# A change to a kernel

A Trainium2 kernel in Tile. Each change is traced through the code before it is run; then its result is given, and at the end why.

## The inputs

From the reference program:

~~~python
kernel_name = 'mk_seq_postln_d1_jaxref_r4_00c25b'
~~~

The reference program's inputs, by name, type and shape:

~~~text
L0_attn_hidden_states: float32 [8, 1024, 256]
L0_attn_Wq: float32 [256, 256]
L0_attn_bq: float32 [256]
L0_attn_Wk: float32 [256, 256]
L0_attn_bk: float32 [256]
L0_attn_Wv: float32 [256, 256]
L0_attn_bv: float32 [256]
L0_attn_Wo: float32 [256, 256]
L0_attn_bo: float32 [256]
L0_attn_gru_const: float32 [1, 16, 1, 1]
L0_attn_gru_W: float32 [8, 16]
L0_attn_gru_b: float32 [8]
L0_attn_rel_embed: float32 [80, 16]
L0_ffn_Wr: float32 [8, 256]
L0_ffn_W1: float32 [8, 256, 1024]
L0_ffn_b1: float32 [8, 1024]
L0_ffn_W2: float32 [8, 1024, 256]
L0_ffn_b2: float32 [8, 256]
L0_ffn_fw1: float32 [256, 1024]
L0_ffn_fb1: float32 [1024]
L0_ffn_fw2: float32 [1024, 256]
L0_ffn_fb2: float32 [256]
~~~

## The kernel

This version passes the check below. Parts that the changes do not touch are left out, as marked.

~~~python
import math
from contextlib import ExitStack
import numpy as np
import concourse.bass as bass
import concourse.tile as tile
from concourse import mybir
from concourse.masks import make_identity
from concourse._compat import with_exitstack
F32 = mybir.dt.float32
BF16 = mybir.dt.bfloat16
I32 = mybir.dt.int32
F32R = mybir.dt.float32r
AF = mybir.ActivationFunctionType
ALU = mybir.AluOpType
AX = mybir.AxisListType
PSUM = bass.MemoryType.PSUM
DRAM = bass.MemoryType.DRAM
P = 128
H, D = 16, 16
NG, HG = 4, 4
E = H * D
NE, TOP_K = 8, 2
# ... lines 23 to 36 stand in the diff
FAR_AWAY = 1 << 20
FULL, GRAN = 3, 256
def bucket_of(rel):
    rel = np.asarray(rel, np.int32)
    nb = NBUCKET // 2
    exact = nb // 2
    dist = np.abs(rel)
    large = np.log(np.maximum(dist, 1).astype(np.float32) / np.float32(exact))
    large = large / np.float32(math.log(MAX_DIST / exact)) * np.float32(nb - exact)
    large = np.minimum((np.float32(exact) + large).astype(np.int32), nb - 1)
    return (rel > 0) * nb + np.where(dist < exact, dist, large)
# ... lines 48 to 52 left out
def tile_attention_moe(
    ctx: ExitStack,
    tc: tile.TileContext,
    x: bass.AP,
    wq: bass.AP,
    wk: bass.AP,
    wv: bass.AP,
# ... lines 60 to 77 left out
):
    nc = tc.nc
    B, N, _ = x.shape
    T = B * N
    NI = N // P
    NCH = N // CH
    IPC = CH // P
    NK = E // P
    NF = FF // P
    CAP = capacity(T)
# ... lines 88 to 91 left out
    keep = ctx.enter_context(tc.tile_pool(name="keep", bufs=1))
    dram = ctx.enter_context(tc.tile_pool(name="dram", bufs=1, space=DRAM))
    xd = dram.tile([ROWS, E + META], F32, name="xd")
    yd = dram.tile([FB0 + 1, E], F32, name="yd")
    ident = keep.tile([P, P], F32, name="ident")
# ... lines 97 to 101 left out
    def layernorm(ypool, ys, outs, tag):
        n = len(ys)
        mv = ypool.tile([P, n, 2], F32, tag=f"mv{tag}", name="mv")
        for t, y in enumerate(ys):
# ... lines 106 to 109 left out
        nc.vector.tensor_scalar(rstd, mv[:, :, 1], EPS, None, ALU.add)
        rs = ypool.tile([P, n], F32, tag=f"rs{tag}", name="rs")
        nc.gpsimd.tensor_tensor(rs, rstd, neghalf[:, :n], ALU.pow)
        for t, (y, o) in enumerate(zip(ys, outs)):
            nc.vector.tensor_scalar(
                o, y, mv[:, t, 0:1], rs[:, t : t + 1], ALU.subtract, ALU.mult
            )
    with ExitStack() as at:
        cst = at.enter_context(tc.tile_pool(name="cst", bufs=1))
        perb = at.enter_context(tc.tile_pool(name="perb", bufs=2))
        once = at.enter_context(tc.tile_pool(name="once", bufs=1))
# ... lines 121 to 127 stand in the diff
        STEPS = NI * NCH
        UNITS = B * UB
# ... lines 130 to 141 stand in the diff
        nc.sync.dma_start(
            out=gb_ld.rearrange("p g o -> p (g o)"), in_=gru_b.to_broadcast([P, 8])
        )
        gw_ld = cst.tile([P, 2, 4], F32, name="gw_ld")
        nc.sync.dma_start(out=gw_ld.rearrange("p g o -> p (g o)"), in_=gru_w)
        gc_sb = cst.tile([P, H], F32, name="gc_sb")
        nc.sync.dma_start(out=gc_sb, in_=gru_c.to_broadcast([P, H]))
        wq_sb = cst.tile([P, NK, E], F32, name="wq_sb")
        wk_sb = cst.tile([P, NK, E], F32, name="wk_sb")
        bq_sb = cst.tile([P, NK], F32, name="bq_sb")
        bk_sb = cst.tile([P, NK], F32, name="bk_sb")
        for sb, src in ((wk_sb, wk), (wq_sb, wq)):
            for k in range(NK):
                nc.scalar.dma_start(
                    out=sb[:, k, :].rearrange("p (h d) -> p h d", d=D),
                    in_=src[k * P : (k + 1) * P, :].rearrange("p (h w) -> p h w", w=32)[
                        :, :, :D
                    ],
                )
        for h in range(H):
            k, r = divmod(h * D, P)
            nc.scalar.dma_start(
                out=bk_sb[r : r + D, k : k + 1],
# ... lines 165 to 173 left out
        bo_sb = cst.tile([P, E], F32, name="bo_sb")
# ... lines 175 to 185 left out
        scale = 1.0 / math.sqrt(D)
# ... lines 187 to 190 left out
        gb = cst.tile([P, 2], F32, name="gb")
# ... lines 192 to 202 left out
        anti = cst.tile([P, P], F32, name="anti")
# ... lines 204 to 208 left out
        ones = cst.tile([P, P], F32, name="ones")
        nc.gpsimd.memset(ones, 1.0)
        later = cst.tile([P, P], F32, name="later")
        nc.gpsimd.memset(later, -1.0)
        nc.gpsimd.affine_select(
            out=later, in_=later, compare_op=ALU.is_gt, fill=0.0, base=0,
            pattern=[[-1, P]], channel_multiplier=1,
        )
        sel = cst.tile([4, 4, 32], F32, name="sel")
        nc.gpsimd.memset(sel, 0.0)
        nc.gpsimd.affine_select(
            out=sel, in_=sel, compare_op=ALU.not_equal, fill=1.0, base=0,
            pattern=[[-1, 4], [0, 32]], channel_multiplier=1,
        )
        rank = cst.tile([P, NE], F32, name="rank")
        nc.gpsimd.iota(
            rank, pattern=[[-1, NE]], base=NE, channel_multiplier=0,
            allow_small_or_imprecise_dtypes=True,
        )
        number = cst.tile([P, NI], F32, name="number")
        nc.gpsimd.iota(
            number, pattern=[[P, NI]], base=0, channel_multiplier=1,
# ... lines 231 to 237 stand in the diff
        nc.vector.tensor_copy(embT, pe[:H, :NBUCKET])
        strip = work.tile([H, STRIP], F32, tag="bias", name="strip")
        buckets = bucket_of(np.arange(STRIP) - EDGE)
        cuts = [0, *(np.flatnonzero(np.diff(buckets)) + 1), STRIP]
        for lo, hi in zip(cuts[:-1], cuts[1:]):
            bk = int(buckets[lo])
            nc.vector.tensor_copy(
                strip[:, int(lo) : int(hi)],
                embT[:, bk : bk + 1].to_broadcast([H, int(hi - lo)]),
            )
        back = work.tile([H, STRIP], F32, tag="bias", name="back")
        for lo, hi in zip(cuts[:-1], cuts[1:]):
            bk = int(buckets[lo])
            nc.vector.tensor_copy(
                back[:, STRIP - int(hi) : STRIP - int(lo)],
                embT[:, bk : bk + 1].to_broadcast([H, int(hi - lo)]),
            )
        nc.sync.dma_start(out=stripd, in_=back)
        blocks = dram.tile([H, P, WIN], F32, name="blocks")
# ... lines 257 to 276 stand in the diff
                "(p r c) -> p r c", p=P, c=E
            )
            r = flat.shape[1]
# ... lines 280 to 285 stand in the diff
        for t in QS:
            nc.gpsimd.tensor_copy(t[R_FAR:], pattern[R_FAR:R_ALL])
        for h in range(HP):
            for part in range(2):
                r = R_FAR + part * NI
                nc.sync.dma_start(out=pattern[r : r + NI, h, :], in_=kcr[:NI, :])
            nc.sync.dma_start(out=pattern[R_SHIFT:R_ALL, h, :], in_=kcr[8:9, :])
        for t in KS:
            nc.gpsimd.tensor_copy(t[R_FAR:], pattern[R_FAR:R_ALL])
        incl = [cst.tile([P, NE + 1, NI], F32, name=f"incl{i}") for i in range(2)]
# ... lines 296 to 298 left out
        at.enter_context(tc.manual_schedule())
        def clearing():
            for rows in (xd[:, :], yd[1:, :]):
                per, width = rows.shape[0] // P, rows.shape[1]
                spread = rows.rearrange("(p n) e -> p n e", p=P)
                for lo in range(0, per, 4):
                    n = min(4, per - lo)
                    nc.sync.dma_start(
                        out=spread[:, lo : lo + n, :],
                        in_=zero[:, :, :width].to_broadcast([P, n, width]),
                    )
                    yield
# ... lines 311 to 330 stand in the diff
                for tt in range(2):
                    for k in range(NK):
                        nc.tensor.matmul(
                            pg[:, tt, :],
                            xT[:, k, (t + tt) * P : (t + tt + 1) * P],
                            wg[:, k].rearrange("p h g -> p (h g)"),
                            start=(k == 0),
                            stop=(k == NK - 1),
                        )
                nc.vector.tensor_tensor(
                    z[:, t : t + 2].rearrange("p t h g -> p (t h) g"),
                    pg.rearrange("p t (h g) -> p (t h) g", g=2),
                    gb.unsqueeze(1).to_broadcast([P, 2 * H, 2]),
                    ALU.add,
# ... lines 345 to 443 stand in the diff
            for j in range(0, NI, 2):
                pv = bank("pv")
                pvv = pv.rearrange("p (j e) -> p j e", j=2)
                for jj in range(2):
                    for k in range(NK):
                        nc.tensor.matmul(
                            pvv[:, jj, :],
                            xT[:, k, (j + jj) * P : (j + jj + 1) * P],
                            wv_sb[:, k, :],
                            start=(k == 0),
                            stop=(k == NK - 1),
                        )
                for jj in range(2):
                    nc.vector.tensor_tensor(
                        v[:, j + jj, :, 0:D],
                        pvv[:, jj, :].rearrange("p (h d) -> p h d", h=H),
                        bv_sb.rearrange("p (h d) -> p h d", h=H),
# ... lines 461 to 466 stand in the diff
                po = bank("po")
                pov = po.rearrange("p (t e) -> p t e", t=2)
                for tt in range(2):
                    for k in range(NK):
                        nc.tensor.matmul(
                            pov[:, tt, :],
# ... lines 473 to 475 left out
                            stop=(k == NK - 1),
                        )
                nc.vector.tensor_tensor(
                    xt[:, t : t + 2, :E], xt[:, t : t + 2, :E], pov, ALU.add
                )
                yield
            mv = rt.tile([P, NI, 2], F32, tag="mva", name="mva")
            for t in range(NI):
                st = rt.tile([P, 6], F32, tag="sta", name="sta")
                nc.vector.bn_stats(st, xt[:, t, :E])
                nc.vector.bn_aggr(mv[:, t, :], st)
                if t % 2:
                    yield
            rstd = rt.tile([P, NI], F32, tag="rstda", name="rstda")
# ... lines 490 to 502 left out
            for t in range(0, NI, 2):
# ... lines 504 to 510 left out
                x1T = rt.tile([P, 2, NK, P], F32, tag="x1T", name="x1T")
# ... lines 512 to 522 left out
            def small(tag, *shape):
                return rt.tile([P, *shape], F32, tag=tag, name=f"{tag}{b}")
# ... lines 525 to 539 left out
            for k in range(TOP_K):
# ... lines 541 to 545 left out
                first = small(f"first{k}", NI)
# ... lines 547 to 605 left out
            for k in range(TOP_K):
                nc.vector.tensor_tensor(oh[k], oh[k], place, ALU.mult)
                s = small(f"s{k}", NI)
                nc.vector.tensor_reduce(s, oh[k], AX.X, ALU.add)
                diff = small(f"diff{k}", NI)
                nc.vector.tensor_tensor(diff, fbrow, s, ALU.subtract)
                nc.vector.tensor_tensor(diff, diff, fell, ALU.mult)
                nc.vector.tensor_tensor(s, s, diff, ALU.add)
                nc.vector.tensor_copy(slot_i[k][:, ts], s)
                nc.vector.tensor_scalar(xt[:, :, M_PL + k], s, 1.0, None, ALU.add)
                nc.vector.tensor_tensor(top[k], top[k], both, ALU.mult)
                nc.vector.tensor_tensor(xt[:, :, M_W + k], top[k], stay, ALU.mult)
                yield
            nc.vector.tensor_tensor(xt[:, :, M_W], xt[:, :, M_W], fell, ALU.add)
            nc.vector.tensor_scalar(
                xt[:, :, M_TOK], number, float(b * N), None, ALU.add
            )
            yield
            for t in range(NI):
                col = b * NI + t
                for k in range(TOP_K):
                    nc.gpsimd.indirect_dma_start(
                        out=xd[:, :],
                        out_offset=bass.IndirectOffsetOnAxis(
                            ap=slot_i[k][:, col : col + 1], axis=0
                        ),
# ... lines 632 to 642 stand in the diff
                nc.sync.dma_start(
# ... lines 644 to 649 stand in the diff
                    in_=fd[b % 2][:, :, hp * HP : (hp + 1) * HP, :].rearrange(
# ... lines 651 to 713 stand in the diff
                for a in range(0, 6, 2):
                    dgb[a] = diagonal(0, a // 2)
# ... lines 716 to 755 stand in the diff
            )
        def stack_shift(u):
            nc.scalar.copy(QS[u % 3][R_SHIFT:R_ALL], STG[R_SHIFT:R_ALL])
# ... lines 759 to 777 stand in the diff
                    me.gb[j][:, :, off : off + hi - lo],
                    ALU.add,
                )
            pr = work.tile([P, HP, CH], F32, tag="pr", name=f"pr{u}_{j}", bufs=3)
            nc.scalar.activation(pr, sc, AF.Exp)
            me.pr = (me.pr if c else []) + [pr]
        def products(u, j, prs):
            b, hp = divmod(u, UB)
            for c in range(NCH):
                for h in range(HP):
                    r = (c * HP + h) * 32
                    nc.tensor.matmul(
                        o_acc[r : r + D + 1, :],
                        batches[b].v[:, j, hp * HP + h, :],
# ... lines 792 to 795 left out
        def finish(u, stage):
            b, hp = divmod(u, UB)
            me = units[u]
            if stage == 0:
                me.osb = work.tile([P, CH], F32, tag="osb", name=f"osb{u}", bufs=1)
                nc.scalar.copy(me.osb, o_acc)
                me.sums = rt.tile([P, 4 * CH // P], F32, tag="sums", name=f"sums{u}")
# ... lines 803 to 809 left out
            elif stage == 1:
                nc.vector.reciprocal(me.sums, me.sums)
                me.recs = rt.tile([4, CH], F32, tag="recs", name=f"recs{u}")
                for r in range(4):
                    nc.sync.dma_start(
                        out=me.recs[r : r + 1, :].rearrange("o (p n) -> o p n", p=32),
                        in_=me.sums[r * 32 : (r + 1) * 32, :],
                    )
            else:
                pb = bank("pb")
                nc.tensor.matmul(
                    pb, sel.rearrange("p h m -> p (h m)"), me.recs, start=True, stop=True
                )
                nc.vector.tensor_tensor(me.osb, me.osb, pb, ALU.mult)
                if hp == 0:
                    batches[b].oD = once.tile([P, NK, N], F32, tag="oD", name=f"oD{b}")
                oD = batches[b].oD
                k, r0 = divmod(hp * HP * D, P)
                for c in range(NCH):
                    for h in range(HP):
                        r = (c * HP + h) * 32
                        nc.sync.dma_start(
                            out=oD[r0 + h * D : r0 + (h + 1) * D, k, c * CH : (c + 1) * CH],
                            in_=me.osb[r : r + D, :],
                        )
# ... lines 835 to 841 stand in the diff
        clear = clearing()
        for u in range(2):
            for which in range(2):
# ... lines 845 to 852 stand in the diff
                stack_shift(0)
        run_out(first)
# ... lines 855 to 900 stand in the diff
            if u and s == 2:
                finish(u - 1, 1)
# ... lines 903 to 909 stand in the diff
        tok = ex.enter_context(tc.tile_pool(name="tok", bufs=4))
        hid = ex.enter_context(tc.tile_pool(name="hid", bufs=2))
        sm = ex.enter_context(tc.tile_pool(name="sm", bufs=3))
        ps_t = ex.enter_context(tc.tile_pool(name="ps_t", bufs=2, space=PSUM))
        ps_h = ex.enter_context(tc.tile_pool(name="ps_h", bufs=4, space=PSUM))
        ps_y = ex.enter_context(tc.tile_pool(name="ps_y", bufs=2, space=PSUM))
        b1_sb = wpool.tile([P, NE + 1, NF], F32, name="b1_sb", bufs=1)
        nc.sync.dma_start(out=b1_sb, in_=b1)
        place1 = wpool.tile([P, IPC], F32, name="place1", bufs=1)
        nc.gpsimd.iota(
            place1, pattern=[[P, IPC]], base=1, channel_multiplier=1,
            allow_small_or_imprecise_dtypes=True,
        )
        of = out.rearrange("b n e -> (b n) e")
        def load_rows(row, size, tag="xs", bufs=3):
            xs = tok.tile(
                [P, size // P, E + META], F32, tag=tag, name=f"xs{row}", bufs=bufs
            )
            nc.sync.dma_start(
                out=xs,
                in_=xd[row : row + size, :].rearrange("(t p) e -> p t e", p=P),
            )
            return xs
        def chunk(e, row, size, xs, w1_sb, w2_sb, b2_sb):
            n = size // P
            xsT = hid.tile([P, NK, CH], F32, tag="xsT", name=f"xsT{row}")
            for k in range(NK):
                pt = ps_t.tile([P, CH], F32, tag="pt", name=f"pt{row}_{k}")
# ... lines 938 to 945 left out
            for k in range(TOP_K):
                end = small(f"end{k}")
# ... lines 948 to 957 left out
            end = ends[0]
            if e < NE:
                end = small("end")
                nc.vector.tensor_tensor(end, ends[0], ends[1], ALU.add)
            dst = small("dst")
# ... lines 963 to 993 left out
            for f in range(NF):
# ... lines 995 to 1003 left out
                nc.scalar.activation(
                    hT[:, f, :size], ph[:, :size], AF.Gelu, bias=b1_sb[:, e, f : f + 1],
                    scale=1.0,
# ... lines 1007 to 1009 left out
                py = ps_y.tile([P, E], F32, tag="py", name=f"py{row}_{t}")
# ... lines 1011 to 1057 left out
        rest = CAP - FULL * CH
        ws = expert_weights(0)
        xs = load_rows(0, CH)
        for e in range(NE):
            count = nc.values_load(counts[0:1, e : e + 1])
            for c in range(FULL):
                if c < FULL - 1:
                    then = load_rows(e * CAP + (c + 1) * CH, CH)
                else:
                    then = load_rows(e * CAP + FULL * CH, rest, "xr", 1)
                    first = load_rows((e + 1) * CAP, CH)
# ... lines 1069 to 1082 left out
def laid_out(inputs):
# ... lines 1084 to 1103 left out
    laid = {
# ... lines 1105 to 1113 left out
        "gru_w": np.tile(i["gru_W"].T, (P // D, 1)),
# ... lines 1115 to 1127 left out
def kernel(**inputs):
# ... lines 1129 to 1133 left out
    args = [
        nc.dram_tensor(name, a.shape, mybir.dt.from_np(a.dtype), kind="ExternalInput").ap()
# ... lines 1136 to 1138 left out
    args.append(nc.dram_tensor("out_0_dram", shape, F32, kind="ExternalOutput").ap())
# ... lines 1140 to 1143 left out
~~~

## The check

Each version is built for the chip and then run in the instruction-level simulator with its race detector on. The run must end, and the outputs must be finite and agree with the reference within bounds. A version can fail by a data race, a semaphore race, a deadlock, NaN or inf, wrong values, a read of memory that it has not written, or a refusal by the build. The simulator fills memory that was never written with NaN and refuses most reads of bytes that still belong to an earlier tile. Tile gives a tile its slot at its first write; tiles of one tag take their slots in the order in which the code first writes them, while other ready work may be reordered; a deadlock over slots is found when the kernel is built. The race detector takes semaphore waits and drains, with what follows from them, as order. Queue order serves between TensorE's matmuls and transposes, except in the row-tile case below; on another engine it does not order a compute instruction's write after an earlier compute instruction's read, whatever the distance. It also counts as data races, when nothing orders them, two engines on one PSUM bank and 32-partition quadrant, reads included; two matmuls from different row tiles of one tiling mode into one bank and quadrant; and two Pool instructions in which different Q7 cores both read or both write the same 16 partitions, the cores being counted from each operand's start partition. A wait on an engine's compute instruction covers its earlier compute instructions. Most reads of SBUF or PSUM bytes last written under another tensor's name are refused, padding included.

## Change 1, to the kernel above

~~~diff
--- before.py
+++ after.py
@@ -23,14 +23,18 @@
 FF = 1024
 NBUCKET, MAX_DIST = 80, 200
 CH = 512
+REACH = 192
 NEAR = 2
 EDGE = (NEAR + 1) * P - 1
 STRIP = 2 * EDGE + 2
-WIN = (2 * NEAR + 1) * P
+WIN = P + 2 * REACH
+HALF = P // 2
+MWIN = (2 * NEAR + 1) * P - HALF
 FAR_ROW, SHIFT_ROW = D, D + 8
 R_FAR, R_SHIFT, R_ALL = 4 * D, 96, 97
 HP = 2
-LEAD = 20
+LEAD = 21
+SHIFT_AT = -(LEAD - 1) % 16
 EPS = 1e-5
 META = 5
 M_TOK, M_PL, M_W = E, E + 1, E + 3
@@ -121,7 +125,7 @@
         work = at.enter_context(tc.tile_pool(name="work", bufs=2))
         rt = at.enter_context(tc.tile_pool(name="rt", bufs=1))
         ps_s = at.enter_context(tc.tile_pool(name="ps_s", bufs=2, space=PSUM))
-        ps_m = at.enter_context(tc.tile_pool(name="ps_m", bufs=2, space=PSUM))
+        ps_m = at.enter_context(tc.tile_pool(name="ps_m", bufs=1, space=PSUM))
         ps_x = at.enter_context(tc.tile_pool(name="ps_x", bufs=1, space=PSUM))
         ps_o = at.enter_context(tc.tile_pool(name="ps_o", bufs=1, space=PSUM))
         UB = H // HP
@@ -130,12 +134,21 @@
         def bank(name):
             return ps_x.tile([P, CH], F32, tag="bank", name=name)
         def load_x(b):
-            xt = perb.tile([P, NI, E + META], F32, tag="xt", name=f"xt{b}")
+            xt = once.tile([P, NI, E + META], F32, tag="xt", name=f"xt{b}")
             nc.sync.dma_start(
                 out=xt[:, :, :E], in_=x[b].rearrange("(t p) e -> p t e", p=P)
             )
-            return xt
-        xt_first = load_x(0)
+            batches[b].xt = xt
+        def load_piece(b, n):
+            xp = work.tile([P, 2, E], F32, tag="xp", name=f"xp{b}_{n}")
+            nc.sync.dma_start(
+                out=xp,
+                in_=x[b, n * 2 * P : (n + 1) * 2 * P, :].rearrange(
+                    "(t p) e -> p t e", p=P
+                ),
+            )
+            return xp
+        first_pieces = [load_piece(0, n) for n in range(2)]
         emb = work.tile([NBUCKET, H], F32, tag="osb", name="emb", bufs=1)
         nc.sync.dma_start(out=emb, in_=rel)
         gb_ld = cst.tile([P, 2, 4], F32, name="gb_ld")
@@ -231,7 +244,7 @@
             allow_small_or_imprecise_dtypes=True,
         )
         stripd = dram.tile([H, STRIP], F32, name="stripd")
-        stripb = dram.tile([H, STRIP], BF16, name="stripb")
+        stripb = dram.tile([2, H, STRIP], BF16, name="stripb")
         pe = bank("pe")
         nc.tensor.transpose(pe[:H, :NBUCKET], emb, ident[:NBUCKET, :NBUCKET])
         embT = cst.tile([H, NBUCKET], F32, name="embT")
@@ -257,20 +270,32 @@
         sd = stripd[:, :]
         nc.sync.dma_start(
             out=blocks,
-            in_=bass.AP(sd.tensor, sd.offset + P, [[STRIP, H], [-1, P], [1, WIN]]),
+            in_=bass.AP(
+                sd.tensor, sd.offset + EDGE + 1 - REACH, [[STRIP, H], [-1, P], [1, WIN]]
+            ),
         )
-        strip16 = work.tile([H, STRIP], BF16, tag="biasb", name="strip16")
-        nc.vector.tensor_copy(strip16, strip)
-        nc.sync.dma_start(out=stripb, in_=strip16)
-        far = bucket_of(np.arange(NEAR * P + 1, N))
-        farn = bucket_of(-np.arange(NEAR * P + 1, N))
+        strip16 = work.tile([H, 2, STRIP], BF16, tag="biasb", name="strip16")
+        nc.vector.memset(strip16, 0.0)
+        nc.vector.tensor_copy(strip16[:, 0, : STRIP - HALF], strip[:, HALF:])
+        nc.vector.tensor_tensor(
+            strip16[:, 1, : STRIP - HALF], strip[:, : STRIP - HALF], strip[:, HALF:],
+            ALU.subtract,
+        )
+        nc.sync.dma_start(out=stripb.rearrange("a h u -> h a u"), in_=strip16)
+        far = bucket_of(np.arange(REACH + 1, N))
+        farn = bucket_of(-np.arange(REACH + 1, N))
         assert len(set(far)) == 1 and len(set(farn)) == 1
-        far_bk = (int(farn[0]), int(far[0]))
+        farb = cst.tile([P, 2, H], F32, name="farb")
+        for side, bk in enumerate((int(farn[0]), int(far[0]))):
+            nc.sync.dma_start(
+                out=farb[:, side, :], in_=rel[bk : bk + 1, :].to_broadcast([P, H])
+            )
         zero = cst.tile([P, 1, E + META], F32, name="zero")
         nc.gpsimd.memset(zero, 0.0)
         gd = [dram.tile([H, N], F32, name=f"gd{i}") for i in range(2)]
         qd = [dram.tile([2, E, N], F32, name=f"qd{i}") for i in range(2)]
         kd = [dram.tile([2, E, N], F32, name=f"kd{i}") for i in range(2)]
+        dd = [dram.tile([2, E, N // 2], F32, name=f"dd{i}") for i in range(2)]
         fd = [dram.tile([2, NI, H, N], F32, name=f"fd{i}") for i in range(2)]
         for t in fd:
             flat = t.rearrange("a j h n -> (a j h n)").rearrange(
@@ -280,6 +305,7 @@
             nc.sync.dma_start(out=flat, in_=zero[:, :, :E].to_broadcast([P, r, E]))
         QS = [cst.tile([R_ALL, HP, N], F32R, name=f"qs{i}") for i in range(3)]
         KS = [cst.tile([R_ALL, HP, N], F32R, name=f"ks{i}") for i in range(3)]
+        KD = [cst.tile([4 * D, HP, N // 2], F32R, name=f"ks_d{i}") for i in range(2)]
         STG = cst.tile([P, HP, N], F32, name="stage")
         pattern = STG
         nc.gpsimd.memset(pattern[R_FAR:], 0.0)
@@ -311,20 +337,24 @@
             nc.sync.dma_start(out=yd[0:1, :], in_=zero[0:1, 0, :E])
         class Batch:
             pass
-        def prologue(b, xt, me):
-            me.xt = xt
+        def prologue(b, pieces):
+            me = batches[b]
             xT = once.tile([P, NK, N], F32, tag="xT", name=f"xT{b}")
-            for k in range(NK):
-                for c in range(NCH):
-                    pt = bank("pt")
-                    for i in range(IPC):
+            for n in range(NI // 2):
+                pt = bank("pt")
+                ptv = pt.rearrange("p (k t n) -> p k t n", k=NK, t=2)
+                for k in range(NK):
+                    for t in range(2):
                         nc.tensor.transpose(
-                            pt[:, i * P : (i + 1) * P],
-                            xt[:, c * IPC + i, k * P : (k + 1) * P],
-                            ident,
+                            ptv[:, k, t, :], pieces[n][:, t, k * P : (k + 1) * P], ident
                         )
-                    nc.scalar.copy(xT[:, k, c * CH : (c + 1) * CH], pt)
-                    yield
+                nc.scalar.copy(
+                    xT[:, :, n * 2 * P : (n + 1) * 2 * P],
+                    pt.rearrange("p (k n) -> p k n", k=NK),
+                )
+                if n + 2 < NI // 2:
+                    pieces.append(load_piece(b, n + 2))
+                yield
             z = work.tile([P, NI, H, 2], F32, tag="z", name="z", bufs=1)
             for t in range(0, NI, 2):
                 pg = bank("pg")[:, : 4 * H].rearrange("p (t m) -> p t m", t=2)
@@ -345,99 +375,105 @@
                 )
                 yield
             z = z.rearrange("p t h g -> p (t h) g")
-            nc.gpsimd.tensor_tensor(
-                xt[:, :, :E], xt[:, :, :E], bo_sb.unsqueeze(1).to_broadcast([P, NI, E]),
-                ALU.add,
-            )
-            yield
             nc.scalar.activation(z, z, AF.Tanh, scale=0.5)
             yield
             nc.vector.tensor_scalar(z, z, 0.5, 0.5, ALU.mult, ALU.add)
-            g = rt.tile([P, NI, H], F32, tag="g", name="g")
+            g3 = rt.tile([P, NI, 3, H], F32, tag="g", name="g")
+            g = g3[:, :, 0, :]
+            za, zb = (z[:, :, i].rearrange("p (t h) -> p t h", t=NI) for i in range(2))
             nc.vector.tensor_tensor(
-                g,
-                z[:, :, 1].rearrange("p (t h) -> p t h", t=NI),
-                gc_sb.unsqueeze(1).to_broadcast([P, NI, H]),
-                ALU.mult,
-            )
-            gf = g.rearrange("p t h -> p (t h)")
-            nc.vector.scalar_tensor_tensor(gf, gf, 1.0, z[:, :, 0], ALU.subtract, ALU.mult)
-            nc.vector.tensor_scalar(gf, gf, 2.0, None, ALU.add)
+                g, zb, gc_sb.unsqueeze(1).to_broadcast([P, NI, H]), ALU.mult
+            )
+            nc.vector.scalar_tensor_tensor(g, g, 1.0, za, ALU.subtract, ALU.mult)
+            nc.vector.tensor_scalar(g, g, 2.0, None, ALU.add)
+            for side in range(2):
+                nc.vector.tensor_tensor(
+                    g3[:, :, 1 + side, :], g,
+                    farb[:, side, :].unsqueeze(1).to_broadcast([P, NI, H]), ALU.mult,
+                )
             yield
             pr = bank("pr")
-            nc.tensor.matmul(pr[:, : NI * H], anti, gf, start=True, stop=True)
+            nc.tensor.matmul(
+                pr[:, : NI * H].rearrange("p (t h) -> p t h", t=NI), anti, g,
+                start=True, stop=True,
+            )
             me.grev = rt.tile([P, NI, H], F32, tag="grev", name="grev", bufs=2)
             nc.vector.tensor_copy(me.grev.rearrange("p t h -> p (t h)"), pr[:, : NI * H])
             yield
             for c in range(NCH):
-                pt = bank("pgt")
+                pt = bank("pgt")[: 3 * H, :]
                 for i in range(IPC):
                     nc.tensor.transpose(
-                        pt[:H, i * P : (i + 1) * P], g[:, c * IPC + i, :], ident
-                    )
-                gT = work.tile([H, CH], F32, tag="qk", name="gT")
-                nc.scalar.copy(gT, pt[:H, :])
-                nc.sync.dma_start(out=gd[b % 2][:, c * CH : (c + 1) * CH], in_=gT)
-                fs = []
-                for side, bk in enumerate(far_bk):
-                    f = rt.tile([H, CH], F32, tag=("far", "x1T")[side], name="far")
-                    nc.scalar.activation(
-                        f, pt[:H, :], AF.Identity, scale=embT[:, bk : bk + 1]
-                    )
-                    fs.append(f)
-                yield
-                for side, f in enumerate(fs):
-                    parts = [
-                        work.tile([H, CH], F32, tag=f"part{i}", name="part")
-                        for i in range(2)
-                    ]
-                    nc.gpsimd.tensor_copy(parts[0].bitcast(F32R), f)
-                    nc.gpsimd.tensor_tensor(
-                        parts[1].bitcast(F32R), f, parts[0], ALU.subtract
-                    )
-                    for i in range(2):
+                        pt[:, i * P : (i + 1) * P],
+                        g3[:, c * IPC + i].rearrange("p s h -> p (s h)"),
+                        ident,
+                    )
+                gT = work.tile([3 * H, CH], F32, tag="qk", name="gT")
+                nc.scalar.copy(gT, pt)
+                part = work.tile([3 * H, CH], F32, tag="part", name="part")
+                nc.vector.tensor_copy(part.bitcast(F32R), pt)
+                rest = rt.tile([3 * H, CH], F32, tag="rest", name="rest")
+                nc.vector.tensor_tensor(rest.bitcast(F32R), pt, part, ALU.subtract)
+                nc.sync.dma_start(out=gd[b % 2][:, c * CH : (c + 1) * CH], in_=gT[:H, :])
+                for i, half in enumerate((part, rest)):
+                    for side in range(2):
                         for j in range(NI):
-                            lo, hi = ((j + NEAR + 1) * P, N) if side == 0 else (
-                                0, (j - NEAR) * P
+                            lo, hi = ((j + 1) * P + REACH, N) if side == 0 else (
+                                0, j * P - REACH
                             )
                             lo, hi = max(lo, c * CH), min(hi, (c + 1) * CH)
                             if lo < hi:
                                 nc.sync.dma_start(
                                     out=fd[b % 2][i, j, :, lo:hi],
-                                    in_=parts[i][:, lo - c * CH : hi - c * CH],
+                                    in_=half[
+                                        (1 + side) * H : (2 + side) * H,
+                                        lo - c * CH : hi - c * CH,
+                                    ],
                                 )
-                    yield
-            for m in range(NK):
+                yield
+            def halves(m):
                 for w_sb, b_sb, dst in ((wk_sb, bk_sb, kd), (wq_sb, bq_sb, qd)):
                     for c in range(NCH):
                         cs = slice(c * CH, (c + 1) * CH)
+                        ms = slice(m * P, (m + 1) * P)
                         pq = bank("pq")
                         for k in range(NK):
                             nc.tensor.matmul(
-                                pq,
-                                w_sb[:, k, m * P : (m + 1) * P],
-                                xT[:, k, cs],
-                                start=(k == 0),
-                                stop=(k == NK - 1),
+                                pq, w_sb[:, k, ms], xT[:, k, cs],
+                                start=(k == 0), stop=(k == NK - 1),
                             )
                         t = work.tile([P, CH], F32, tag="qk", name="qk")
                         nc.scalar.activation(
                             t, pq, AF.Identity, bias=b_sb[:, m : m + 1], scale=1.0
                         )
-                        parts = [
-                            work.tile([P, CH], F32, tag=f"part{i}", name="part")
-                            for i in range(2)
-                        ]
-                        nc.gpsimd.tensor_copy(parts[0].bitcast(F32R), t)
-                        nc.gpsimd.tensor_tensor(
-                            parts[1].bitcast(F32R), t, parts[0], ALU.subtract
-                        )
-                        for i in range(2):
+                        if dst is kd:
+                            dif = rt.tile([P, 2, CH // 2], F32, tag="dif", name="dif")
+                            tv = t.rearrange("p (j a n) -> p j a n", a=2, n=HALF)
+                            nc.vector.tensor_tensor(
+                                dif[:, 1, :].rearrange("p (j n) -> p j n", n=HALF),
+                                tv[:, :, 0, :], tv[:, :, 1, :], ALU.subtract,
+                            )
+                            nc.vector.tensor_copy(
+                                dif[:, 0, :].bitcast(F32R), dif[:, 1, :]
+                            )
+                            nc.vector.tensor_tensor(
+                                dif[:, 1, :].bitcast(F32R), dif[:, 1, :], dif[:, 0, :],
+                                ALU.subtract,
+                            )
                             nc.sync.dma_start(
-                                out=dst[b % 2][i, m * P : (m + 1) * P, cs], in_=parts[i]
+                                out=dd[b % 2][
+                                    :, ms, c * (CH // 2) : (c + 1) * (CH // 2)
+                                ].rearrange("a r n -> r a n"),
+                                in_=dif,
                             )
-                        me.rows = m * P if c < NCH - 1 or dst is kd else (m + 1) * P
+                        part = work.tile([P, CH], F32, tag="part", name="part")
+                        nc.gpsimd.tensor_copy(part.bitcast(F32R), t)
+                        nc.gpsimd.tensor_tensor(t.bitcast(F32R), t, part, ALU.subtract)
+                        for i, half in enumerate((part, t)):
+                            nc.sync.dma_start(out=dst[b % 2][i, ms, cs], in_=half)
                         yield
+                me.rows = (m + 1) * P
+            yield from halves(0)
             v = perb.tile([P, NI, H, D + 1], F32, tag="v", name=f"v{b}")
             me.v = v
             nc.gpsimd.memset(v[:, :, :, D : D + 1], 1.0)
@@ -461,6 +497,13 @@
                         ALU.add,
                     )
                 yield
+            yield from halves(1)
+        def add_bias(b, t):
+            xt = batches[b].xt
+            nc.gpsimd.tensor_tensor(
+                xt[:, t : t + 2, :E], xt[:, t : t + 2, :E],
+                bo_sb.unsqueeze(1).to_broadcast([P, 2, E]), ALU.add,
+            )
         def epilogue(b, me):
             xt, oD = me.xt, me.oD
             for t in range(0, NI, 2):
@@ -632,11 +675,12 @@
                         in_=xt[:, t, :],
                         in_offset=None,
                     )
-                yield
+                    yield
         batches = [Batch() for _ in range(B)]
         units = [Batch() for _ in range(UNITS)]
         def load_unit(u, which):
             b, hp = divmod(u, UB)
+            assert batches[b].rows >= (hp + 1) * HP * D
             src, order = ((kd[b % 2], (0, 1, 0, 1)), (qd[b % 2], (0, 0, 1, 1)))[which]
             for r, part in enumerate(order):
                 rows = src[part, hp * HP * D : (hp + 1) * HP * D, :]
@@ -644,6 +688,12 @@
                     out=STG[r * D : (r + 1) * D, :, :],
                     in_=rows.rearrange("(h d) n -> d h n", d=D),
                 )
+                if not which:
+                    rows = dd[b % 2][part, hp * HP * D : (hp + 1) * HP * D, :]
+                    nc.sync.dma_start(
+                        out=STG[R_FAR + r * D : R_FAR + (r + 1) * D, :, : N // 2],
+                        in_=rows.rearrange("(h d) n -> d h n", d=D),
+                    )
             if which:
                 nc.sync.dma_start(
                     out=STG[R_FAR : R_FAR + 2 * NI, :, :],
@@ -651,63 +701,102 @@
                         "a j h n -> (a j) h n"
                     ),
                 )
-                biasb = work.tile([P, HP, WIN], BF16, tag="biasb", name=f"biasb{u}")
-                sd = stripb[:, :]
-                nc.sync.dma_start(
-                    out=biasb,
-                    in_=bass.AP(
-                        sd.tensor, sd.offset + hp * HP * STRIP,
-                        [[1, P], [STRIP, HP], [1, WIN]],
-                    ),
-                )
+                biasb = work.tile([P, HP * 2 * MWIN + HALF], BF16, tag="biasb", name=f"biasb{u}")
+                view = biasb[:, : HP * 2 * MWIN].rearrange(
+                    "p (h a u) -> p h a u", h=HP, a=2
+                )
+                sd = stripb[:, :, :]
+                for a in range(2):
+                    nc.sync.dma_start(
+                        out=view[:, :, a, :],
+                        in_=bass.AP(
+                            sd.tensor, sd.offset + (a * H + hp * HP) * STRIP,
+                            [[1, P], [STRIP, HP], [1, MWIN]],
+                        ),
+                    )
+                nc.gpsimd.memset(view[:HALF, :, :, :HALF], 0.0)
+                nc.gpsimd.memset(view[HALF:, :, :, MWIN - HALF :], 0.0)
                 units[u].biasb = biasb
         def stack(u, which):
             dst, n = ((KS, R_FAR), (QS, R_FAR + 2 * NI))[which]
             nc.gpsimd.tensor_copy(dst[u % 3][:n], STG[:n])
+            if not which:
+                nc.gpsimd.tensor_copy(KD[u % 2], STG[R_FAR:, :, : N // 2])
         def load_bias(u):
-            b, hp = divmod(u, UB)
+            hp = u % UB
             bias = work.tile([P, HP, WIN], F32, tag="bias", name=f"bias{u}")
             nc.sync.dma_start(
                 out=bias,
                 in_=blocks[hp * HP : (hp + 1) * HP, :, :].rearrange("h p u -> p h u"),
             )
-            gates = work.tile([P, HP, N], F32, tag="gates", name=f"gates{u}")
+            units[u].bias, units[u].gates, units[u].gb = bias, {}, {}
+        SPLIT = 3
+        def load_gates(u, which):
+            b, hp = divmod(u, UB)
+            lo, hi = (near(0)[0], near(SPLIT - 1)[1]) if which == 0 else (
+                near(SPLIT)[0], near(NI - 1)[1]
+            )
+            gates = rt.tile([P, HP, hi - lo], F32, tag=f"gates{which}", name=f"gates{u}")
             gr = gd[b % 2][:, :]
             nc.sync.dma_start(
                 out=gates,
-                in_=bass.AP(gr.tensor, gr.offset + hp * HP * N, [[0, P], [N, HP], [1, N]]),
-            )
-            units[u].bias, units[u].gates, units[u].gb = bias, gates, {}
+                in_=bass.AP(
+                    gr.tensor, gr.offset + hp * HP * N + lo, [[0, P], [N, HP], [1, hi - lo]]
+                ),
+            )
+            units[u].gates[which] = lo, gates
         def near(j):
-            return max(j - NEAR, 0) * P, min(j + NEAR + 1, NI) * P
+            return max(j * P - REACH, 0), min((j + 1) * P + REACH, N)
         def gate_biases(u, j):
             me = units[u]
             lo, hi = near(j)
-            off = lo - (j - NEAR) * P
+            off = lo - (j * P - REACH)
+            at, gates = me.gates[int(j >= SPLIT)]
             gb_ = work.tile([P, HP, WIN], F32, tag="gb", name=f"gb{u}_{j}", bufs=3)
             nc.gpsimd.tensor_tensor(
                 gb_[:, :, off : off + hi - lo],
                 me.bias[:, :, off : off + hi - lo],
-                me.gates[:, :, lo:hi],
+                gates[:, :, lo - at : hi - at],
                 ALU.mult,
             )
             me.gb[j] = gb_
         def diagonal(u, i):
             b, hp = divmod(u, UB)
             dg = work.tile([P, HP, P], BF16, tag="dgb", name=f"dgb{u}_{i}", bufs=5)
-            nc.gpsimd.tensor_tensor(
-                dg,
-                anti.unsqueeze(1).to_broadcast([P, HP, P]),
-                batches[b].grev[:, i, hp * HP : (hp + 1) * HP]
-                .unsqueeze(2)
-                .to_broadcast([P, HP, P]),
-                ALU.mult,
-            )
+            for h in range(HP):
+                n = hp * HP + h
+                nc.vector.tensor_scalar(
+                    dg[:, h, :], anti, batches[b].grev[:, i, n : n + 1], None, ALU.mult
+                )
             return dg
         dgb = {}
-        def maxima(m):
+        def half_scores(m, a):
             u, n = divmod(m, STEPS)
             i, h = divmod(n, HP)
+            me = units[u]
+            lo, hi = max(i - NEAR, 0), min(i + NEAR + 1, NI)
+            pm = ps_m.tile([P, NI, HALF], F32, tag=f"pm{a}", name=f"pm{a}")
+            if a:
+                rows, keys = R_FAR, KD[u % 2][:, h, :].rearrange("p (j n) -> p j n", n=HALF)
+            else:
+                rows = R_SHIFT
+                keys = KS[u % 3][:R_SHIFT, h, :].rearrange("p (j n) -> p j n", n=P)[:, :, HALF:]
+            nc.tensor.matmul(
+                pm, QS[u % 3][:rows, h, i * P : (i + 1) * P], keys, start=True, stop=False
+            )
+            at = (h * 2 + a) * MWIN + (lo - i + NEAR) * P
+            nc.tensor.matmul(
+                pm[:, lo:hi, :],
+                dgb[m - h][:, h, :],
+                me.biasb[:, at : at + (hi - lo) * P].rearrange("p (j n) -> p j n", n=P)[
+                    :, :, :HALF
+                ],
+                start=False,
+                stop=True,
+            )
+            return pm
+        def max_first(m):
+            u, n = divmod(m, STEPS)
             me = units[u]
             ahead = m + 6
             if m == 0:
@@ -716,40 +805,35 @@
             if ahead % 2 == 0 and ahead < UNITS * STEPS:
                 dgb[ahead] = diagonal(ahead // STEPS, ahead % STEPS // HP)
             if n == 0:
-                me.mh = rt.tile([P, HP, NI, NCH], F32, tag="mh", name=f"mh{u}", bufs=2)
-            qs, ks = QS[u % 3], KS[u % 3]
-            for kc in range(NCH):
-                lo = max(i - NEAR, kc * IPC)
-                hi = min(i + NEAR + 1, (kc + 1) * IPC)
-                pm = ps_m.tile([P, CH], F32, tag="pm", name="pm")
-                nc.tensor.matmul(
-                    pm,
-                    qs[:R_SHIFT, h, i * P : (i + 1) * P],
-                    ks[:R_SHIFT, h, kc * CH : (kc + 1) * CH],
-                    start=True,
-                    stop=(hi <= lo),
-                )
-                if hi > lo:
-                    nc.tensor.matmul(
-                        pm[:, (lo - kc * IPC) * P : (hi - kc * IPC) * P],
-                        dgb[m - h][:, h, :],
-                        me.biasb[:, h, (lo - i + NEAR) * P : (hi - i + NEAR) * P],
-                        start=False,
-                        stop=True,
-                    )
-                nc.vector.tensor_reduce(me.mh[:, h, i, kc : kc + 1], pm, AX.X, ALU.max)
-            if n == STEPS - 1:
-                me.mr = rt.tile([P, HP * NI], F32, tag="mr", name=f"mr{u}", bufs=2)
-                nc.vector.tensor_reduce(
-                    me.mr, me.mh.rearrange("p h i c -> p (h i) c"), AX.X, ALU.max,
-                    negate=True,
-                )
+                me.mh = rt.tile([P, HP, NI], F32, tag="mh", name=f"mh{u}", bufs=2)
+            me.over = rt.tile([P, CH], F32, tag="over", name="over")
+            nc.scalar.activation(
+                me.over, half_scores(m, 1).rearrange("p j n -> p (j n)"), AF.Relu
+            )
+        def max_second(m):
+            units[m // STEPS].rest = half_scores(m, 0)
+        def max_fold(m):
+            u, n = divmod(m, STEPS)
+            i, h = divmod(n, HP)
+            me = units[u]
+            nc.vector.tensor_tensor_reduce(
+                out=me.over,
+                in0=me.rest.rearrange("p j n -> p (j n)"),
+                in1=me.over,
+                scale=1.0,
+                scalar=-3.0e38,
+                op0=ALU.add,
+                op1=ALU.max,
+                accum_out=me.mh[:, h, i : i + 1],
+            )
         def shift(u):
             me = units[u]
             pmr = bank("pmr")
-            nc.tensor.transpose(pmr[: HP * NI, :P], me.mr, ident)
+            nc.tensor.transpose(
+                pmr[: HP * NI, :P], me.mh.rearrange("p h i -> p (h i)"), ident
+            )
             row = rt.tile([HP * NI, P], F32, tag="row", name=f"row{u}", bufs=2)
-            nc.scalar.copy(row, pmr[: HP * NI, :P])
+            nc.scalar.mul(row, pmr[: HP * NI, :P], -1.0)
             nc.sync.dma_start(
                 out=STG[R_SHIFT:R_ALL].rearrange("o h (i q) -> o (h i) q", q=P),
                 in_=row,
@@ -759,19 +843,22 @@
         def scores(u, j, c):
             me = units[u]
             qs, ks = QS[u % 3], KS[u % 3]
-            sc = ps_s.tile([P, HP, CH], F32, tag="sc", name=f"sc{u}_{j}")
+            me.sc = ps_s.tile([P, HP, CH], F32, tag="sc", name=f"sc{u}_{j}")
             for h in range(HP):
                 nc.tensor.matmul(
-                    sc[:, h, :],
+                    me.sc[:, h, :],
                     ks[:, h, j * P : (j + 1) * P],
                     qs[:, h, c * CH : (c + 1) * CH],
                     start=True,
                     stop=True,
                 )
+        def exps(u, j, c):
+            me = units[u]
+            sc = me.sc
             lo, hi = near(j)
             lo, hi = max(lo, c * CH), min(hi, (c + 1) * CH)
             if lo < hi:
-                off = lo - (j - NEAR) * P
+                off = lo - (j * P - REACH)
                 nc.vector.tensor_tensor(
                     sc[:, :, lo - c * CH : hi - c * CH],
                     sc[:, :, lo - c * CH : hi - c * CH],
@@ -835,7 +922,7 @@
         def run_out(gen):
             for _ in gen:
                 pass
-        first = prologue(0, xt_first, batches[0])
+        first = prologue(0, first_pieces)
         batches[0].rows = 0
         while batches[0].rows < P:
             next(first)
@@ -845,8 +932,13 @@
                 load_unit(u, which)
                 stack(u, which)
         load_bias(0)
+        for which in range(2):
+            load_gates(0, which)
         for m in range(LEAD):
-            maxima(m)
+            max_first(m)
+            max_second(m)
+            if m < LEAD - 1:
+                max_fold(m)
             next(first, None)
             if m == STEPS:
                 shift(0)
@@ -855,46 +947,68 @@
         for j in range(2):
             gate_biases(0, j)
         G = UNITS * STEPS
-        fill = iter(())
-        def chain(b):
+        fills = []
+        def end(b):
             if b:
                 yield from epilogue(b - 1, batches[b - 1])
+                yield
+                yield
+            load_x(b)
+            for _ in range(4):
+                yield
+            for t in range(0, NI, 2):
+                add_bias(b, t)
+                yield
+        def begin(b):
             if b + 1 < B:
-                xt = load_x(b + 1)
-                for _ in range(6):
-                    yield
-                yield from prologue(b + 1, xt, batches[b + 1])
+                batches[b + 1].rows = 0
+                pieces = [load_piece(b + 1, n) for n in range(2)]
+                yield
+                yield
+                yield from prologue(b + 1, pieces)
         for g in range(G + 7):
             u, s = divmod(g, STEPS)
             j, c = divmod(s, NCH)
             b, sb = divmod(g, UB * STEPS)
+            m = g + LEAD
             if g < G:
                 if sb == 8:
-                    fill = chain(b)
-                for which, at_ in enumerate((3, 7)):
+                    for f in fills:
+                        assert next(f, None) is None
+                    fills = [end(b), begin(b)]
+                for which, at_ in enumerate((1, 5)):
                     if u + 2 < UNITS:
                         if s == at_:
                             load_unit(u + 2, which)
                         if s == at_ + 3:
                             stack(u + 2, which)
-                if s == 8 and u + 1 < UNITS:
-                    load_bias(u + 1)
+                if u + 1 < UNITS:
+                    if s == 8:
+                        load_bias(u + 1)
+                    for which, at_ in enumerate((9, 12)):
+                        if s == at_:
+                            load_gates(u + 1, which)
                 scores(u, j, c)
+                if m <= G:
+                    max_fold(m - 1)
+                if m < G:
+                    max_first(m)
+                exps(u, j, c)
             if c == 0 and 0 < g <= G:
                 pu, pj = (u, j - 1) if j else (u - 1, NI - 1)
                 products(pu, pj, prs)
             if c == 1 and g < G:
                 prs = units[u].pr
             if g < G:
+                if m < G:
+                    max_second(m)
                 if c == 0:
                     gu, gj = divmod(g // 2 + 2, NI)
                     if gu < UNITS:
                         gate_biases(gu, gj)
-                if g + LEAD < G:
-                    maxima(g + LEAD)
-                if s == STEPS - LEAD % STEPS and u + 1 < UNITS:
+                if s == SHIFT_AT and u + 1 < UNITS:
                     shift(u + 1)
-                if s == STEPS - LEAD % STEPS + 2 and u + 1 < UNITS:
+                if s == SHIFT_AT + 2 and u + 1 < UNITS:
                     stack_shift(u + 1)
             if u and s == 0:
                 finish(u - 1, 0)
@@ -903,7 +1017,9 @@
             if u and s == 5:
                 finish(u - 1, 2)
             next(clear, None)
-            next(fill, None)
+            for f in fills[g % 2 :] + fills[: g % 2]:
+                if next(f, run_out) is not run_out:
+                    break
         run_out(epilogue(B - 1, batches[B - 1]))
     with ExitStack() as ex:
         wpool = ex.enter_context(tc.tile_pool(name="wpool", bufs=2))
~~~

### Trace

1. The diff in order.
 - Constants: REACH=192, WIN=512, HALF=64, MWIN=576, LEAD=21, SHIFT_AT=12.
 - `ps_m` drops to bufs=1 with two tags.
 - `xt` moves to `once`; `xp` pieces feed `xT`.
 - `stripb` holds two planes; `blocks` starts at a new offset; `farb`, `dd` and `KD` are new.
 - The prologue gets 3-way `g3`, `part`/`rest`, `dif` and `halves`; `add_bias` is separate.
 - `load_unit` also fills STG rows 64-127; `biasb` has two planes with zeroed corners.
 - `gates` splits into two `rt` tags; `diagonal` moves to VectorE.
 - `maxima` becomes first/second/fold; `mr` goes; scores and exps split; two fill generators replace one.

2. PSUM. `sc` takes 2x2 banks, `pm0` and `pm1` one each, `bank` one, `o_acc` one: 8, which fits. Each `pm` is [P,8,64] fp32, exactly 2 KiB.

3. SBUF in bytes per partition. Added: KD 8192, xp 4096, biasb 4352, rest/dif/over 6144, g 1024. Removed: xt 8352, gates 5120, bias 2048, gb 3072, part tags 4096, far 2048. The net is about -0.9 KiB, so space does not grow.

4. Is the new maximum correct? `dif` is `tv[:, :, 0, :]` minus `tv[:, :, 1, :]`, the first minus the second half of a key block. `pm1` uses KD, `pm0` uses `[:, :, HALF:]`; Relu of the difference plus the second half gives the larger of the two. Far rows are equal over a block and cancel in `pm1`. KD columns are c*256+j*64+n, matching `n=HALF`. The part order (0,1,0,1) against (0,0,1,1) gives all four products.

5. Bias window of the maxima. Contraction row p stands for query q=127-p, so the strip index 127-q+128(j-i+2)+kk minus 383 is key minus query. Plane 0 is shifted by 64 for second-half keys; plane 1 is the difference. For j=i-2, near ends at i*128+64, so q>=64 (p<64) must be zero: `view[:HALF, :, :, :HALF]`. For j=i+2, q<64 must be zero: `view[HALF:, :, :, MWIN - HALF :]`, columns 512-575. The largest strip index is 127+575=702, below 704.

6. Can the slice leave `biasb`? The last plane starts at 3*576=1728, plus 640 gives 2368, the allocated width. The last block reads only its first 64 columns, ending at 2304, so the unwritten tail is never consumed.

7. Gated bias. `blocks` gives back[192-p+u], relative position 192+p-u; the key is jP+p and the query jP-192+u, which agree. Indices 65 to 703 lie in 768. Far rows start at distance 193; bucket_of gives 20+19.69, truncated to 39, the cap, so the assert holds on both sides. `farb` side 0 uses `farn`, for queries above the key.

8. Does loading KD rows into STG destroy row 96 in use? `load_unit(u+2, 0)` is at s=1, its stack at s=4; the second pair at s=5 and s=8; shift at s=12; `stack_shift` at s=14. Shift rewrites the whole of row 96, and the next load is s=1. The `pattern` copies to KS and QS precede all loads. All of STG[64:128, :, :512] is written by four DMAs before the KD copy, which starts legally at 64 and 0.

9. Pool cores. The KD copy reads STG 64-79 on core 0, and the later `stack(u,1)` reads them on core 4. Between them the fd DMA rewrites rows 64-79, so it waits for the first and the second waits for it. The corner memsets hit disjoint partitions and follow the DMAs into the same tile; Tile draws those waits.

10. Buffer rotation. At g=16u+4 `stack(u+2,0)` writes KD[u%2]; maxima of unit u ended long before, and unit u+1 uses the other until g=16u+10. KS and QS at (u+2)%3 belonged to u-1, whose scores ended at 16u-1. Unit u+2 maxima start at g=16u+11, after s=8.

11. Pipeline of `over`, `rest`, `pm`. Warm-up m=20 leaves its fold open; g=0 does fold(20), first(21), second(21). At a unit boundary each unit holds its own `over` and `rest`. At m=G only the fold runs. Every new tile is first written after the old one's last read in issue order, so one slot cannot lock.

12. Shift: at g=16u+12 fold(16u+32) has run, so unit u+1 (last m=16u+31) is complete; `mh` has two slots. The row is negated in `nc.scalar.mul`, replacing `negate=True`.

13. Gates. Gate0 spans 0-576 for j 0-2, gate1 192-1024 for j 3-7. For unit u, j=2 runs at s=0 and j=7 at s=10; reloads are at s=9 and s=12. Unit u+1 j=0 runs at s=12, j=3 at s=2. Both are in time.

14. PSUM readers of `pgt`: ScalarE copies `gT` while VectorE copies `part` from one bank. The Trainium skill on PSUM calls even read against read a collision between engines. Tile serialises same-bank pairs of different engines within one tensor, which closes it. VectorE subtract takes one PSUM and one SBUF input, and so does the fold.

15. In `halves`, `t` is overwritten by Pool after VectorE reads it for `dif`; that is a tracked WAR. The sources and destinations of the DMAs in `halves` are all F32, so HWDGE has no cast there.

16. Pieces: slots of `xp` are 2; piece n+2 loads after piece n's transposes. `xT` copy is [P,2,256] on both sides.

17. Fills. `assert next(f, None) is None` is true also for a bare yield, so it guards nothing and counts decide. `begin` needs about 20 calls to reach 128 rows; at every other g from sb=8 that is about sb=48, before the load at sb=97. In all it takes about 28. `end` has 10 own yields plus the epilogue's; visible ones are 4+4+16, with others left out. There are 128 steps, so ample room appears, though the omitted yields cannot be counted.

18. `oD` has one slot, and batch b writes it at sb=21. Alternation runs the four po steps at sb=8,10,12,14, so the old reads are issued earlier. `load_x(b)` comes after the old epilogue, and the final epilogue has its own `xt`.

19. No fault is established. The riskiest access is the KD load over STG row 96; it is closed by `if s == SHIFT_AT + 2`, which empties the row before the next `load_unit`. Remaining doubt lies in the omitted yield count and in the builder's acceptance of the fused reduce. The forecast is that the version passes.

Verdict before the run: it passes the check (chance of passing: 82 in 100).

### Result

The version passed the check. It also gave the right result on a Trainium2 chip.

## Why change 1 passed

A near version deadlocked:

~~~text
DeadlockException: Deadlock detected!
Tile pm0_5242 (needed by I-5243, InstMatmult from kernel.py::777) is waiting for a slot of tag 'pm0' (without tag= or offset=, a tile's tag is its name) of pool 'ps_m' (bufs=1); all of that tag's slots are held by pm0_5205.
Tile x1T_5215 (needed by I-5216, InstTensorCopy from kernel.py::548) is waiting for a slot of tag 'x1T' (without tag= or offset=, a tile's tag is its name) of pool 'rt' (bufs=1); all of that tag's slots are held by far_5185.
Tile gb10_5_5278 (needed by I-5279, InstTensorTensor from kernel.py::749) is waiting for a slot of tag 'gb' of pool 'work' (bufs=3); all of that tag's slots are held by gb10_2_5079, gb10_3_5144, gb10_4_5208.
[cut]
~~~

From that version to this one (the hunks that bear on the fault; 3 others are left out):

~~~diff
--- before.py
+++ after.py
@@ -375,43 +379,43 @@
             yield
             nc.vector.tensor_scalar(z, z, 0.5, 0.5, ALU.mult, ALU.add)
-            g = rt.tile([P, NI, H], F32, tag="g", name="g")
+            g3 = rt.tile([P, NI, 3, H], F32, tag="g", name="g")
+            g = g3[:, :, 0, :]
+            za, zb = (z[:, :, i].rearrange("p (t h) -> p t h", t=NI) for i in range(2))
             nc.vector.tensor_tensor(
-                g,
-                z[:, :, 1].rearrange("p (t h) -> p t h", t=NI),
-                gc_sb.unsqueeze(1).to_broadcast([P, NI, H]),
-                ALU.mult,
-            )
-            gf = g.rearrange("p t h -> p (t h)")
-            nc.vector.scalar_tensor_tensor(gf, gf, 1.0, z[:, :, 0], ALU.subtract, ALU.mult)
-            nc.vector.tensor_scalar(gf, gf, 2.0, None, ALU.add)
+                g, zb, gc_sb.unsqueeze(1).to_broadcast([P, NI, H]), ALU.mult
+            )
+            nc.vector.scalar_tensor_tensor(g, g, 1.0, za, ALU.subtract, ALU.mult)
+            nc.vector.tensor_scalar(g, g, 2.0, None, ALU.add)
+            for side in range(2):
+                nc.vector.tensor_tensor(
+                    g3[:, :, 1 + side, :], g,
+                    farb[:, side, :].unsqueeze(1).to_broadcast([P, NI, H]), ALU.mult,
+                )
             yield
             pr = bank("pr")
-            nc.tensor.matmul(pr[:, : NI * H], anti, gf, start=True, stop=True)
+            nc.tensor.matmul(
+                pr[:, : NI * H].rearrange("p (t h) -> p t h", t=NI), anti, g,
+                start=True, stop=True,
+            )
             me.grev = rt.tile([P, NI, H], F32, tag="grev", name="grev", bufs=2)
             nc.vector.tensor_copy(me.grev.rearrange("p t h -> p (t h)"), pr[:, : NI * H])
             yield
             for c in range(NCH):
-                pt = bank("pgt")
+                pt = bank("pgt")[: 3 * H, :]
                 for i in range(IPC):
                     nc.tensor.transpose(
-                        pt[:H, i * P : (i + 1) * P], g[:, c * IPC + i, :], ident
-                    )
-                gT = work.tile([H, CH], F32, tag="qk", name="gT")
-                nc.scalar.copy(gT, pt[:H, :])
-                nc.sync.dma_start(out=gd[b % 2][:, c * CH : (c + 1) * CH], in_=gT)
-                fs = []
-                for side, bk in enumerate(far_bk):
-                    f = rt.tile([H, CH], F32, tag=("far", "x1T")[side], name="far")
-                    nc.scalar.activation(
-                        f, pt[:H, :], AF.Identity, scale=embT[:, bk : bk + 1]
-                    )
-                    fs.append(f)
-                yield
-                for side, f in enumerate(fs):
-                    part = work.tile([H, CH], F32, tag="part", name="part")
-                    nc.gpsimd.tensor_copy(part.bitcast(F32R), f)
-                    nc.gpsimd.tensor_tensor(f.bitcast(F32R), f, part, ALU.subtract)
-                    parts = part, f
-                    for i in range(2):
+                        pt[:, i * P : (i + 1) * P],
+                        g3[:, c * IPC + i].rearrange("p s h -> p (s h)"),
+                        ident,
+                    )
+                gT = work.tile([3 * H, CH], F32, tag="qk", name="gT")
+                nc.scalar.copy(gT, pt)
+                part = work.tile([3 * H, CH], F32, tag="part", name="part")
+                nc.vector.tensor_copy(part.bitcast(F32R), pt)
+                rest = rt.tile([3 * H, CH], F32, tag="rest", name="rest")
+                nc.vector.tensor_tensor(rest.bitcast(F32R), pt, part, ALU.subtract)
+                nc.sync.dma_start(out=gd[b % 2][:, c * CH : (c + 1) * CH], in_=gT[:H, :])
+                for i, half in enumerate((part, rest)):
+                    for side in range(2):
                         for j in range(NI):
                             lo, hi = ((j + 1) * P + REACH, N) if side == 0 else (
~~~

The risky place is the new pair `fills = [end(b), begin(b)]`, which alternates the old batch's epilogue with the next batch's prologue. In the near version the prologue wrote a `far` tile under `tag=("far", "x1T")[side]`, yielded, and only later issued its Pool readers. Between the two, the epilogue asked for its own `x1T`, and `rt` has bufs=1.

The message shows `x1T_5215` waiting for `far_5185`. The rest of the circle is likely, since the message names only slots and is cut. The TensorCopy into `x1T` stands on ScalarE ahead of the Relu into `over`, for which the folds on VectorE wait, with the bias adds behind them. So `gb10_2` is not freed for `gb10_5`, and `pm0_5205` is not freed for `pm0_5242`. On Pool, the reader of `far_5185` stands behind the multiply into `gb10_5`. That takes each engine in code order under `manual_schedule()`, an inference. The slot rule comes from the check's text and the message.

The passing version has no `far` tile. `rest = rt.tile([3 * H, CH], F32, tag="rest", name="rest")` has its own tag, and it is written and handed to its DMAs before the next `yield`. `x1T` now serves the epilogue alone. The first kernel shared the tag safely because its one `chain` finished `epilogue` before starting `prologue`.

The trace in hindsight. The forecast was right. Step 11 came nearest: one slot cannot lock when the old tile's last read is issued first. It applied this to `over`, `rest` and `pm`, not to a tag shared by the two generators. Step 3 booked "far 2048" as space only, and step 17 counted calls without asking which tags both generators use, so the real risk was not closed.

Step 17 is false at "visible ones are 4+4+16". The printed epilogue also yields twice in the `TOP_K` loop that fills `M_W`, and once after `M_TOK`, so 27 are visible, not 24. Its claim of ample room rested on left-out yields; the pass settles that for this run, as it does the builder's acceptance of the fused reduce. The chip run gave the right result too.

To carry over. When a change interleaves two generators that used to run one after the other, list every single-slot tag both of them use, and check that neither holds such a tile across a `yield` while the other can ask for the slot.
